# A change to a kernel

A Trainium2 kernel in raw Bass. Each change is traced through the code before it is run; then its result is given, and at the end why.

## The inputs

From the reference program:

~~~python
kernel_name = 'mk_conv_attn_hybrid_d4_conv_nchw512_r4_ca5826'
~~~

The reference program's inputs, by name, type and shape:

~~~text
x: float32 [4, 128, 16, 32]
L0_conv_w_qkv: float32 [128, 384]
L0_conv_b_qkv: float32 [384]
L0_conv_w_out: float32 [128, 128]
L0_conv_b_out: float32 [128]
L0_conv_gamma1: float32 [128]
L0_conv_beta1: float32 [128]
L0_conv_gamma2: float32 [128]
L0_conv_beta2: float32 [128]
L1_conv_Wq: float32 [192, 128]
L1_conv_Wk: float32 [192, 128]
L1_conv_Wv: float32 [128, 128]
L1_conv_Wout: float32 [128, 128]
L1_conv_bout: float32 [128]
L2_attn_in_proj_weight: float32 [384, 128]
L2_attn_in_proj_bias: float32 [384]
L2_attn_out_weight: float32 [128, 128]
L2_attn_out_bias: float32 [128]
L2_ffn_W1: float32 [512, 128]
L2_ffn_b1: float32 [512]
L2_ffn_W2: float32 [512, 512]
L2_ffn_b2: float32 [512]
L2_ffn_W3: float32 [128, 512]
L2_ffn_b3: float32 [128]
L3_attn_Wq: float32 [128, 128]
L3_attn_Wk: float32 [128, 128]
L3_attn_Wv: float32 [128, 128]
L3_attn_Wff1: float32 [128, 128]
L3_attn_bff1: float32 [128]
L3_attn_Wff2: float32 [128, 128]
L3_attn_bff2: float32 [128]
L3_ffn_gate_w: float32 [8, 128]
L3_ffn_base_w1: float32 [8, 256, 128]
L3_ffn_spline_w1: float32 [8, 256, 128, 8]
L3_ffn_scaler_w1: float32 [8, 256, 128]
L3_ffn_base_w2: float32 [8, 256, 128]
L3_ffn_spline_w2: float32 [8, 256, 128, 8]
L3_ffn_scaler_w2: float32 [8, 256, 128]
L3_ffn_base_w3: float32 [8, 128, 256]
L3_ffn_spline_w3: float32 [8, 128, 256, 8]
L3_ffn_scaler_w3: float32 [8, 128, 256]
~~~

## The kernel

This version passes the check below. Parts that the changes do not touch are left out, as marked.

~~~python
from contextlib import ExitStack
import numpy as np
import concourse.bass as bass
from concourse import mybir
F32 = mybir.dt.float32
BF16 = mybir.dt.bfloat16
F16 = mybir.dt.float16
ALU = mybir.AluOpType
ACT = mybir.ActivationFunctionType
AX = mybir.AxisListType
B = 4
C = 128
S = 512
# ... lines 14 to 19 left out
KH = HID // P
# ... lines 21 to 27 left out
STEPS = S - 1
DT = 1.0 / STEPS
# ... lines 30 to 32 left out
UN = 73
# ... lines 34 to 37 left out
class Signals:
    def __init__(self, nc, stage):
        self.nc, self.stage, self.sem, self.per, self.n = nc, stage, {}, {}, {}
    def add(self, **per):
        for name, k in per.items():
            self.sem[name] = self.nc.alloc_semaphore(name=f"{self.stage}_{name}")
            self.per[name], self.n[name] = k, 0
# ... lines 45 to 47 left out
    def seq(self, eng, ins, name, i=None):
        self.up(ins, name)
        self.wait(eng, name, self.n[name], i)
    def wait(self, eng, name, n, i=None):
        if i is None:
            if n > 0:
                eng.wait_ge(self.sem[name], n)
        elif self.per[name]:
            eng.wait_ge(self.sem[name], i * self.per[name] + n)
# ... lines 57 to 61 left out
    sg.up(pe.matmul(mean_ps, ones, src, start=True, stop=True), "ln_mean")
    sg.wait(pe, "ln_sq", k, i)
    sg.up(pe.matmul(var_ps, ones, sq, start=True, stop=True), "ln_var")
# ... lines 65 to 68 left out
    sg.up(act.activation(sd, var_ps, ACT.Sqrt, bias=eps), "ln_sd")
def layer_norm_dve(dve, sg, src, xc, sd, mean_ps, dst, k, i, gamma=None, beta=None):
# ... lines 71 to 79 left out
def inverse_root_act(act, sg, sd, var_ps, eps, var_sig, n, done):
    sg.wait(act, var_sig, n)
    sg.up(act.activation(sd, var_ps, ACT.Sqrt, bias=eps), done)
def global_attention(nc, t):
    UNITS, TASKS = HEADS * QT, 2 * B
    GROUPS = 4
    with ExitStack() as ctx:
        def sb(name, shape, dt=F32):
            return ctx.enter_context(nc.sbuf_tensor(name, shape, dt))
        def ps(name):
            return ctx.enter_context(nc.psum_tensor(name, [P, S], F32))
        sg = Signals(nc, "global")
        sg.add(ga_loads=0, ga_loads_sp=0, x_load=0, preset=0, zeros=0, zero_rows=0, ew_load=0, ew_scaled=0, ew_store=0,
               g_stats=0, g_mean=0, g_ps=0, g_means=0, g_dev=0, g_dev2=0, g_var_ps=0, g_sd=0, g_rsd=0, gx=0, small=0,
               n1_mean=0, n1_cent=0, n1_sq=0, n1_var=0, n1_sd=0, n1_rsd=0, n1_mul=0, xn=0,
               q_ps=0, k_ps=0, v_ps=0, qm=0, khat=0, vhat=0, a_ps=0, a_max=0, nm_ps=0, qhat=0, c_ps=0, prob=0, pv=0, o_copy=0,
               sum_ps=0, r_done=0, o_ps=0, o_norm=0, n2_mean=0, n2_cent=0, n2_sq=0, n2_var=0, n2_sd=0, n2_rsd=0, n2_mul=0, on=0,
               out_ps=0, x1_part=0, x1_done=0, x2_done=0, n3_mean=0, n3_cent=0, n3_sq=0, n3_var=0, n3_sd=0, n3_rsd=0, z_done=0)
# ... lines 98 to 104 left out
        rr, oT, on = sb("rr", [P, S]), sb("oT", [P, S]), sb("on", [P, S])
# ... lines 106 to 136 left out
        layer, batch = lambda n: n // B, lambda n: n % B
# ... lines 138 to 164 left out
        def project(n):
            l, b = layer(n), batch(n)
# ... lines 167 to 170 left out
        def _(pe):
# ... lines 172 to 186 left out
            def queries(n):
                x, wq, _, _, ready = project(n)
                sg.wait(pe, ready, batch(n) + 1)
                if n == 0:
                    sg.wait(pe, "n1_sd", B)
                else:
                    sg.wait(pe, "qhat", 2 * n - 2)
                    if n >= 3:
                        sg.wait(pe, "x1_part" if layer(n - 3) == 0 else "x2_done", batch(n - 3) + 1)
                if layer(n):
                    pe.matmul(pM[:], w1qe[:], emb[:], start=True, stop=False)
                sg.up(pe.matmul(pM[:], wq, x[:], start=not layer(n), stop=True), "q_ps")
            def keys(n):
                x, _, wk, _, _ = project(n)
                sg.wait(pe, "qm", 2 * n + 2)
                if layer(n):
                    pe.matmul(pM[:], w1ke[:], emb[:], start=True, stop=False)
                sg.up(pe.matmul(pM[:], wk, x[:], start=not layer(n), stop=True), "k_ps")
            def values(n):
                x, _, _, wv, _ = project(n)
                sg.wait(pe, "khat", 2 * n + 2)
                for j in range(QT):
                    o = pM[:, j * C:(j + 1) * C]
                    ins = pe.matmul(o, x[:, j * P:(j + 1) * P], wv, start=True, stop=bool(layer(n)))
                    if layer(n) == 0:
# ... lines 212 to 250 left out
            def finish(n, u):
                l, b = layer(n), batch(n)
# ... lines 253 to 319 left out
        def _(act):
# ... lines 321 to 330 left out
            def projected(n, name, dst, p):
                l, k = layer(n), 0 if name == "qm" else 2
# ... lines 333 to 360 left out
            for n in range(TASKS + 2):
                for u in range(UNITS):
                    if n >= 2:
                        if u == 1:
                            copy_o(n - 2, 1)
                        elif u == 13 and layer(n - 2) == 0:
                            sg.wait(act, "n2_cent", batch(n - 2) + 1)
                            sg.up(act.activation(sq[0][:], xc[0][:], ACT.Square), "n2_sq")
                        elif u == 16 and layer(n - 2) == 0:
# ... lines 370 to 388 left out
        def _(dve):
            def inverse(x, sig, n, done):
                sg.wait(dve, sig, n)
                sg.up(dve.reciprocal(x, x), done)
# ... lines 393 to 446 left out
            def finish(n, u):
                l, b = layer(n), batch(n)
# ... lines 449 to 468 left out
                    sg.up(dve.tensor_scalar(on[:], xc[0][:], cols[:, 5:6], cols[:, 6:7], ALU.mult, ALU.add), "on")
# ... lines 470 to 514 left out
def batch_attention(nc, t):
    with ExitStack() as ctx:
        def sb(name, shape, dt=F32):
            return ctx.enter_context(nc.sbuf_tensor(name, shape, dt))
        def ps(name):
            return ctx.enter_context(nc.psum_tensor(name, [P, S], F32))
        sg = Signals(nc, "batch")
        sg.add(ba_loads=0, zs_done=1, qkv_ps=B, qkv_done=B, ba_step=4 * B + 6, ba_shift=1, ba_exp=1, attn_done=B, ot_ps=1,
               ot_done=1, proj_ps=1, x3_done=1)
# ... lines 524 to 540 left out
                sg.up(sp.dma_start(dst, src), "ba_loads", 16)
        @block.tensor
        def _(pe):
            sg.wait(pe, "ba_loads", 16 * len(loads))
            with pe.Fori(0, QT) as i:
                sg.wait(pe, "zs_done", 1, i)
                for b in range(B):
                    if b >= 2:
                        sg.wait(pe, "qkv_done", b - 1, i)
                    pe.matmul(pq[b % 2][:, 0:3 * C], zs[:, b, :], w[:], start=True, stop=False)
                    sg.up(pe.matmul(pq[b % 2][:, 0:3 * C], one[:], brow[:], start=False, stop=True), "qkv_ps")
                for b in range(B):
                    sg.wait(pe, "attn_done", b + 1, i)
                    ins = pe.transpose(pt[:, b * P:(b + 1) * P], o[:, b, :], t.ident[:])
                sg.up(ins, "ot_ps")
                sg.wait(pe, "ot_done", 1, i)
                sg.up(pe.matmul(pp[:], wo[:], oT[:].rearrange("p b n -> p (b n)"), start=True, stop=True), "proj_ps")
        @block.scalar
        def _(act):
            with act.Fori(0, QT) as i:
                for b in range(B):
                    sg.wait(act, "qkv_ps", b + 1, i)
                    sg.up(act.activation(qkv[:, b, :], pq[b % 2][:, 0:3 * C], ACT.Copy), "qkv_done")
                sg.wait(act, "ba_shift", 1, i)
                sg.up(act.activation(sc[:], sc[:], ACT.Exp, scale=DH ** -0.5), "ba_exp")
                sg.wait(act, "ot_ps", 1, i)
                sg.up(act.activation(oT[:].rearrange("p b n -> p (b n)"), pt[:], ACT.Copy), "ot_done")
        @block.vector
        def _(dve):
            with dve.Fori(0, QT) as i:
                tile = lambda x: x[:, :, bass.ds(i * P, P)]
                sg.seq(dve, dve.tensor_scalar(zs[:], tile(t.z), 0.0, None, ALU.add), "zs_done", i)
                sg.wait(dve, "qkv_done", B, i)
                keys, values = qkv[:, :, C:2 * C], qkv[:, :, 2 * C:3 * C]
                cube = prod[:].rearrange("p (b c) -> p b c", b=B)
                for b in range(B):
                    query = qkv[:, b:b + 1, 0:C].to_broadcast([P, B, C])
                    sg.seq(dve, dve.tensor_tensor(cube, query, keys, ALU.mult), "ba_step", i)
                    sg.seq(dve, dve.tensor_reduce(sc[:, b].rearrange("p k h -> p (k h)"),
                                                  prod[:].rearrange("p (g d) -> p g d", d=DH), AX.X, ALU.add), "ba_step", i)
                bykey = sc[:].rearrange("p b k h -> p b h k")
                sg.seq(dve, dve.tensor_reduce(mx[:], bykey, AX.X, ALU.max), "ba_step", i)
                for b in range(B):
                    ins = dve.tensor_tensor(sc[:, b], sc[:, b], mx[:, b:b + 1, :].to_broadcast([P, B, HEADS]), ALU.subtract)
                    if b < B - 1:
                        sg.seq(dve, ins, "ba_step", i)
                sg.seq(dve, ins, "ba_shift", i)
                sg.wait(dve, "ba_exp", 1, i)
                sg.seq(dve, dve.tensor_reduce(rs[:], bykey, AX.X, ALU.add), "ba_step", i)
                sg.seq(dve, dve.reciprocal(rs[:], rs[:]), "ba_step", i)
                for b in range(B):
                    sg.seq(dve, dve.tensor_tensor(prod[:].rearrange("p (k h d) -> p k h d", k=B, h=HEADS),
                                                  values.rearrange("p k (h d) -> p k h d", d=DH),
                                                  sc[:, b].rearrange("p k (h o) -> p k h o", o=1).to_broadcast([P, B, HEADS, DH]),
                                                  ALU.mult), "ba_step", i)
                    sg.seq(dve, dve.tensor_reduce(o[:, b, :], prod[:].rearrange("p (k c) -> p c k", k=B), AX.X, ALU.add), "ba_step", i)
                    ob = o[:, b, :].rearrange("p (h d) -> p h d", d=DH)
                    sg.seq(dve, dve.tensor_tensor(ob, ob, rs[:, b, :].rearrange("p (h o) -> p h o", o=1).to_broadcast([P, HEADS, DH]),
                                                  ALU.mult), "attn_done", i)
                sg.wait(dve, "proj_ps", 1, i)
                sg.seq(dve, dve.scalar_tensor_tensor(out=tile(t.x3), in0=pp[:].rearrange("p (b n) -> p b n", b=B), scalar=bo[:, 0:1],
                                                     in1=tile(t.x2), op0=ALU.add, op1=ALU.add), "x3_done", i)
        for name in sg.per:
            if sg.per[name]:
                sg.check(name)
def flow(nc, t):
    NV = KH * B
    GROUPS = [(0, 1), (2, 3)]
    G = len(GROUPS)
    LIFT = 4096.0
    BLOCKS = [("h", 1, 1), ("h", 1, 2), ("h", 0, 2), ("h", 0, 1), ("h", 1, 0), ("l", 0, 3), ("h", 0, 0), ("l", 1, 0), ("l", 1, 1),
              ("l", 1, 2), ("l", 0, 0), ("h", 2, 0), ("h", 3, 1), ("l", 0, 1), ("h", 3, 0), ("h", 2, 1), ("l", 2, 0), ("l", 2, 1),
              ("l", 3, 0), ("l", 3, 1), ("l", 1, 3), ("l", 0, 2), ("l", 3, 2), ("h", 3, 2), ("h", 3, 3), ("l", 2, 3), ("l", 2, 2),
              ("h", 2, 2), ("l", 3, 3), ("h", 0, 3), ("h", 2, 3), ("h", 1, 3)]
    with ExitStack() as ctx:
        def sb(name, shape, dt=F32):
            return ctx.enter_context(nc.sbuf_tensor(name, shape, dt))
        sg = Signals(nc, "flow")
        sg.add(fl_loads=0, y_mm=0, y_step=0, y_act=0, w13_ps=0, w13_done=0, v_ps=0, prep=0, part=0, rest=0,
               ones_set=0, wm_ps=0, zeros=0, cleared=0, scales=0, large_set=0, k_ps=0, slope=0, states=0)
# ... lines 621 to 628 stand in the diff
        b1, b2, b3 = sb("b1", [P, KH]), sb("b2", [P, KH]), sb("b3", [P, 1])
        yc, ysq, ysd, y0, b3dt = sb("yc", [P, B]), sb("ysq", [P, B]), sb("ysd", [P, B]), sb("y0", [P, B]), sb("b3dt", [P, 1])
        wb3, hb = sb("wb3", [P, KH]), sb("hb", [P, NV])
        r, y1, b2s, zero = sb("r", [P, 4, NV]), sb("y1", [P, NV]), sb("b2s", [P, NV]), sb("zero", [P, B], F16)
        third, minus, twice, base = sb("third", [P, NV]), sb("minus", [P, NV]), sb("twice", [P, NV]), sb("base", [P, NV])
        wmax, wpow, winv, wdiag = sb("wmax", [P, 2]), sb("wpow", [2, 1]), sb("winv", [2, 1]), sb("wdiag", [2, 4])
        wscale, wup, unscale2, coefs = sb("wscale", [P, 2]), sb("wup", [P, 2]), sb("unscale2", [P, 1]), sb("coefs", [P, 3])
        wtop, large = sb("wtop", [P, 1]), sb("large", [P, 1], mybir.dt.int32)
        COEFS = [c * WLOW / WMAX for c in (DT / 2, DT, DT / 6)]
        H1, H2 = sb("H1", [P, NV, 3], F16), sb("H2", [P, NV, 3], F16)
        h1, h2 = sb("h1", [P, NV, 3]), sb("h2", [P, 4, NV, 3])
        L1, L2 = sb("L1", [P, NV, 3], F16), sb("L2", [P, NV, 3], F16)
        inner, outer, both = sb("inner", [P, NV]), sb("outer", [P, NV]), sb("both", [P, NV])
        hist = sb("hist_h", [P, KH, S, B])
        slope, Y, ones1 = sb("slope_d", [P, S, B]), sb("Y", [P, B, S]), sb("ones1", [P, S])
        raw = ExpertWeights(sb, "f")
        p1, p2 = (ctx.enter_context(nc.psum_tensor(n, [P, KH, S], F32)) for n in ("p1", "p2"))
        pw = [p1[:, n, :] for n in range(2)]
        py, pv = p2[:, 0, :], p2[:, 1, :]
        cols = lambda x, q: x[:, B * q[0]:B * q[-1] + B]
        mb = lambda x: x.rearrange("p (m b) -> p m b", b=B)
        flat = lambda x: x.rearrange("p n s -> p (n s)")
        sums = lambda x: x[:, :, 0:B]
        splits = [(w2f[:], lambda q: W2[:, q]), (w13f[:], lambda q: W13[:, q])]
        a = t.dram
        col = lambda ap: ap.rearrange("(p o) -> p o", o=1)
        loads = [(w1[:], a["ff_w1"]), (w3n[:], a["L2_ffn_W3"]), (w2f[:], a["ff_w2"]), (w3[:], a["ff_w3"]), (b1[:], a["ff_b1"]),
                 (b3[:], col(a["L2_ffn_b3"]))] + [(b2[:, m:m + 1], col(a["L2_ffn_b2"][P * m:P * m + P])) for m in range(KH)]
        block = ctx.enter_context(nc.Block())
        @block.sync
        def _(sp):
            for dst, src in loads:
                sg.up(sp.dma_start(dst, src), "fl_loads", 16)
            for e in range(STEPS // UN):
                raw.load(sp, t.dram, e, sg, "ew_load")
                sg.wait(sp, "ew_scaled", e + 1)
                raw.store(sp, t, e, sg, "ew_store")
                sg.wait(sp, "ew_store", 16 * ExpertWeights.STORES * (e + 1))
        @block.gpsimd
        def _(pool):
            sg.up(pool.memset(ones1[:], 1.0), "ones_set")
            sg.up(pool.memset(minus[:], -4.0 / 3.0), "ones_set")
            sg.up(pool.memset(hist[:, :, STEPS:S, :], 0.0), "ones_set")
            sg.up(pool.memset(zero[:], 0.0), "zeros")
            for x in (H1, H2):
                sg.up(pool.memset(x[:, :, 1], LIFT), "zeros")
                sg.up(pool.memset(x[:, :, 2], 0.0), "zeros")
            sg.up(pool.memset(h1[:, :, 1], 0.0), "zeros")
            sg.up(pool.memset(h1[:, :, 2], -1.0), "zeros")
            for e in range(4):
                sg.up(pool.memset(h2[:, e, :, 1], 0.0), "zeros")
# ... lines 680 to 710 stand in the diff
                terms = [(W[:, q, k, P * m:P * m + P], H[:, columns, 0]) for q in range(NP)] if part == "h" else [
                    (WD[:, k, P * m:P * m + P], L[:, columns, 1])]
                for n, (weights, x) in enumerate(terms):
                    ins = pe.matmul(out[:, m, 0:B], weights, x, start=False, stop=(left[m] == 0 and n == len(terms) - 1), skip_group_check=True)
                if owed and all(left[c] == 0 for c in owed[0]):
                    sg.up(ins, done)
                    owed.pop(0)
            assert not owed
        @block.tensor
        def _(pe):
            sg.wait(pe, "fl_loads", 16 * len(loads))
            sg.up(pe.matmul(py[:, 0:B], t.ones[:], t.x3[:, :, 0], start=True, stop=True), "y_mm")
            sg.wait(pe, "y_act", 1)
            sg.up(pe.matmul(py[:, 0:B], t.ones[:], ysq[:], start=True, stop=True), "y_mm")
            for k in range(KH):
                if k >= 2:
                    sg.wait(pe, "w13_done", k - 1)
                sg.up(pe.matmul(pw[k % 2], w3n[:, P * k:P * k + P], w1[:], start=True, stop=True), "w13_ps")
            sg.wait(pe, "y_step", 3)
            for m in range(KH):
                pe.matmul(pv[:, B * m:B * m + B], w1[:, P * m:P * m + P], y0[:], start=True, stop=True)
            for m in range(KH):
                ins = pe.matmul(pv[:, NV + m:NV + m + 1], w1[:, P * m:P * m + P], b3[:], start=True, stop=True)
            sg.up(ins, "v_ps")
            sg.wait(pe, "scales", 2)
            sg.up(pe.transpose(py[0:2, :P], wmax[:], t.ident[:]), "wm_ps")
            sg.wait(pe, "scales", 8)
            sg.up(pe.matmul(py[:, 0:4], t.ones[0:2, :], wdiag[:], start=True, stop=True), "wm_ps")
            sg.wait(pe, "rest", 2)
            sg.wait(pe, "zeros", 1)
            for x in (p1, p2):
                for m in range(KH):
# ... lines 743 to 754 stand in the diff
                if j >= 2:
                    sg.wait(pe, "slope", j - 1)
                for k in range(KH):
                    ins = pe.matmul(pw[j % 2], w3[:, k, :], hist[:, k, BLK * j:BLK * j + BLK, :].rearrange("p s b -> p (s b)"),
                                    start=(k == 0), stop=(k == KH - 1))
                sg.up(ins, "k_ps")
        @block.scalar
        def _(act):
            sg.wait(act, "y_step", 1)
            sg.up(act.activation(ysq[:], yc[:], ACT.Square), "y_act")
            sg.wait(act, "y_mm", 2)
            sg.up(act.activation(ysd[:], py[:, 0:B], ACT.Sqrt, bias=t.eps[:]), "y_act")
            for k in range(KH):
                sg.wait(act, "w13_ps", k + 1)
                sg.up(act.activation(w13f[:, k, :], pw[k % 2], ACT.Copy), "w13_done")
            sg.wait(act, "w13_done", KH)
            for q in range(NP):
                for n, (full, split) in enumerate(splits):
                    if q:
                        sg.wait(act, "rest", 2 * (q - 1) + n + 1)
                    elif n == 0:
                        sg.wait(act, "scales", 16)
                    sg.up(act.activation(split(q), full, ACT.Copy), "part")
            for n, (wd, whole) in enumerate(((W2D, W2), (W13D, W13))):
                sg.wait(act, "part", n + 1)
                sg.up(act.activation(wd[:], whole[:, 0], ACT.Copy, scale=1.0 / LIFT), "part")
# ... lines 781 to 798 stand in the diff
            is_large = act.value_load(large[0:1, 0:1], min_val=0, max_val=1)
            counted = dict(sg.n)
            with act.If(is_large == 0):
                steps(WLOW / WMAX, COEFS)
            sg.n.update(counted)
            with act.Else():
                steps(unscale2[:, 0:1], [coefs[:, n:n + 1] for n in range(3)])
        @block.vector
        def _(dve):
            sg.wait(dve, "y_mm", 1)
            sg.seq(dve, dve.tensor_tensor(yc[:], t.x3[:, :, 0], py[:, 0:B], ALU.subtract), "y_step")
            sg.wait(dve, "y_act", 2)
            sg.seq(dve, dve.reciprocal(ysd[:], ysd[:]), "y_step")
            sg.seq(dve, dve.tensor_tensor(y0[:], yc[:], ysd[:], ALU.mult), "y_step")
            sg.wait(dve, "v_ps", 1)
            wide = lambda x: x.rearrange("p (m o) -> p m o", o=1).to_broadcast([P, KH, B])
            sg.seq(dve, dve.tensor_copy(wb3[:], pv[:, NV:NV + KH]), "prep")
            sg.seq(dve, dve.tensor_scalar(b3dt[:], b3[:], DT, None, ALU.mult), "prep")
            sg.seq(dve, dve.tensor_tensor(mb(y1[:]), mb(pv[:, 0:NV]), wide(b1[:]), ALU.add), "prep")
            sg.seq(dve, dve.tensor_reduce(wmax[:, 0:1], w2f[:].rearrange("p k n -> p (k n)"), AX.X, ALU.max, apply_absolute_value=True), "scales")
            sg.wait(dve, "w13_done", KH)
            sg.seq(dve, dve.tensor_reduce(wmax[:, 1:2], w13f[:].rearrange("p k n -> p (k n)"), AX.X, ALU.max, apply_absolute_value=True), "scales")
            sg.wait(dve, "wm_ps", 1)
            sg.seq(dve, dve.tensor_reduce(wpow[:], py[0:2, 0:P], AX.X, ALU.max), "scales")
            sg.seq(dve, dve.tensor_scalar(wpow[:], wpow[:], WLOW, None, ALU.max), "scales")
            bits = lambda x: x.bitcast(mybir.dt.int32)
            sg.seq(dve, dve.tensor_scalar(bits(wpow[:]), bits(wpow[:]), 255 << 23, None, ALU.bitwise_and), "scales")
            sg.seq(dve, dve.tensor_scalar(bits(winv[:]), bits(wpow[:]), -1, 254 << 23, ALU.mult, ALU.add), "scales")
            for n, x in enumerate((wpow, winv)):
                sg.seq(dve, dve.tensor_scalar(wdiag[:, 2 * n:2 * n + 2], t.ident[0:2, 0:2], x[:, 0:1], None, ALU.mult), "scales")
            sg.wait(dve, "wm_ps", 2)
            sg.seq(dve, dve.tensor_reduce(wtop[:], py[:, 0:2], AX.X, ALU.max), "prep")
            sg.seq(dve, dve.tensor_scalar(large[:], wtop[:], WLOW / C, None, ALU.is_gt), "large_set")
            sg.seq(dve, dve.tensor_scalar(wscale[:], py[:, 2:4], C * WMAX, None, ALU.mult), "scales")
            sg.seq(dve, dve.tensor_scalar(wup[:], py[:, 2:4], C * WMAX, None, ALU.mult), "scales")
            sg.seq(dve, dve.tensor_scalar(unscale2[:], py[:, 0:1], C / WMAX, None, ALU.mult), "scales")
            for n, c in enumerate((DT / 2, DT, DT / 6)):
                sg.seq(dve, dve.tensor_scalar(coefs[:, n:n + 1], py[:, 1:2], C / WMAX * c, None, ALU.mult), "scales")
            sg.seq(dve, dve.tensor_scalar(mb(hb[:]), wide(wb3[:]), wup[:, 1:2], None, ALU.mult), "prep")
            sg.seq(dve, dve.tensor_scalar(mb(b2s[:]), wide(b2[:]), wup[:, 0:1], None, ALU.mult), "prep")
            for x, n in ((w2f[:], 0), (w13f[:], 1)):
                sg.seq(dve, dve.tensor_scalar(x, x, wscale[:, n:n + 1], None, ALU.mult), "scales")
            for q in range(NP - 1):
                for n, (full, split) in enumerate(splits):
                    sg.wait(dve, "part", 2 * q + n + 1)
# ... lines 844 to 868 stand in the diff
                            if w == 4:
                                dve.wait_ge(sg.sem["ew_load"], i * (16 * ExpertWeights.LOADS) + 16 * ExpertWeights.LOADS)
                            ins = raw.scale_half(dve, (w - 4) // 2, w % 2)
# ... lines 872 to 878 stand in the diff
                sg.wait(dve, "k_ps", j + 1)
                sg.seq(dve, dve.tensor_scalar(slope[:, BLK * j:BLK * j + BLK, :].rearrange("p s b -> p (s b)"), pw[j % 2],
                                              DT / 6, b3dt[:, 0:1], ALU.mult, ALU.add), "slope")
            sg.seq(dve, dve.tensor_copy(Y[:, :, 0], y0[:]), "states")
            for b in range(B):
                sg.seq(dve, dve.tensor_tensor_scan(Y[:, b, 1:S], ones1[:, 0:STEPS], slope[:, 0:STEPS, b], y0[:, b:b + 1],
                                                   ALU.mult, ALU.add), "states")
            sg.seq(dve, dve.tensor_tensor(t.x4[:], t.x3[:], Y[:], ALU.add), "states")
        for name in sg.per:
            if sg.per[name]:
                sg.check(name)
class ExpertWeights:
    LOADS, STORES, PARTS = 9, 2, 3 * NB + 2
    def __init__(self, sb, n):
        self.first, self.second = sb(f"raw12_{n}", [P, 2, NF, FF]), sb(f"raw3_{n}", [P, 2, NF, C])
        self.s12, self.s3 = sb(f"raw_s12_{n}", [P, 2, FF]), sb(f"raw_s3_{n}", [P, 2, C])
    def load(self, eng, dram, e, sg, loaded):
        first, second = self.first, self.second
        whole = lambda n: dram[n][e]
        halves = lambda n: whole(n).rearrange("p (k x) -> p k x", k=2)
        for w in range(2):
            sg.up(eng.dma_start(first[:, w, 0:NB, :].rearrange("p c o -> p (c o)"), whole(f"spline{w + 1}")), loaded, 16)
            sg.up(eng.dma_start(first[:, w, NB, :], whole(f"base{w + 1}")), loaded, 16)
            sg.up(eng.dma_start(self.s12[:, w, :], whole(f"scaler{w + 1}")), loaded, 16)
        sg.up(eng.dma_start(second[:, :, 0:NB, :].rearrange("p k c o -> p k (c o)"), halves("spline3")), loaded, 16)
        sg.up(eng.dma_start(second[:, :, NB, :], halves("base3")), loaded, 16)
        sg.up(eng.dma_start(self.s3[:], halves("scaler3")), loaded, 16)
    def scale(self, dve, n):
        first, second = self.first, self.second
        if n < 2 * NB:
            x = first[:, n % 2, n // 2, :]
            return dve.tensor_tensor(x, x, self.s12[:, n % 2, :], ALU.mult)
        if n < 3 * NB:
            x = second[:, :, n - 2 * NB, :]
            return dve.tensor_tensor(x, x, self.s3[:], ALU.mult)
        x = (first if n == 3 * NB else second)[:, :, NB, :]
        return dve.tensor_scalar(x, x, 0.5, None, ALU.mult)
    def scale_half(self, dve, n, k):
        first, second = self.first, self.second
        if n < 2 * NB:
            x = first[:, n % 2, n // 2, C * k:C * k + C]
            return dve.tensor_tensor(x, x, self.s12[:, n % 2, C * k:C * k + C], ALU.mult)
        if n < 3 * NB:
            x = second[:, k, n - 2 * NB, :]
            return dve.tensor_tensor(x, x, self.s3[:, k, :], ALU.mult)
        x = (first if n == 3 * NB else second)[:, k, NB, :]
        return dve.tensor_scalar(x, x, 0.5, None, ALU.mult)
    def store(self, eng, t, e, sg, stored):
        whole = lambda x: x[e]
        sg.up(eng.dma_start(whole(t.w12_scaled), self.first[:].rearrange("p w c o -> p (w c o)")), stored, 16)
        sg.up(eng.dma_start(whole(t.w3_scaled), self.second[:].rearrange("p k c o -> p (k c o)")), stored, 16)
def window_attention(nc, t):
    with ExitStack() as ctx:
        def sb(name, shape, dt=F32):
            return ctx.enter_context(nc.sbuf_tensor(name, shape, dt))
        def ps(name):
            return ctx.enter_context(nc.psum_tensor(name, [P, S], F32))
        R = DIL
        sg = Signals(nc, "window")
        sg.add(wa_loads=0, vzero=0, xb_done=1, dve_step=3, ln_mean=2, ln_var=2, ln_sq=2, ln_sd=2, ln_cent=2, ln_out=2,
               wq_ps=1, wk_ps=1, wv_ps=1, wq_done=1, wk_done=1, wv_done=1, wqm=HEADS, wscore=HEADS, wmask=HEADS, wmax=2 * HEADS,
               wprob=HEADS, wpadw=HEADS, wsum=3 * HEADS, wnorm=HEADS, wtrans=HEADS, wcopy=HEADS, wpv=HEADS, wo_done=1,
               f_ps=1, f_done=1, g_ps=1, g_done=1, x5_done=1, logit_ps=1, wa_end=3)
        xb, z, xc, sq, sd = (sb("w" + n, [P, S]) for n in ("xb", "z", "xc", "sq", "sd"))
        qT, kT, xa, f, g, x5, z5 = (sb("w" + n, [P, S]) for n in ("qT", "kT", "xa", "f", "g", "x5", "z5"))
        qm = [sb(f"wqm{n}", [P, S]) for n in range(2)]
        V = sb("wV", [P, R, HEADS * VW])
        sc = [sb(f"wsc{n}", [P, R, P]) for n in range(2)]
        PT = [sb(f"wPT{n}", [P, R, P]) for n in range(2)]
        m, padw, rs = ([sb(f"w{name}{n}", [P, R]) for n in range(2)] for name in ("m", "padw", "rs"))
        w = {n: sb("wa_" + n, [P, C]) for n in ("q", "k", "v", "f1", "f2")}
        bias, gate, band, pads = sb("wa_bias", [P, 2]), sb("wa_gate", [P, NE]), sb("wa_band", [P, P]), sb("wa_pads", [P, 2])
        pS, pT, pM = [ps("wpS0"), ps("wpS1")], [ps("wpT0"), ps("wpT1")], [ps(f"wpM{n}") for n in range(3)]
        pO = ps("wpO")
        a = t.dram
        col = lambda ap: ap.rearrange("(p o) -> p o", o=1)
        loads = [(w["q"][:], a["L3_attn_Wq"]), (w["k"][:], a["L3_attn_Wk"]), (w["v"][:], a["L3_attn_Wv"]), (w["f1"][:], a["L3_attn_Wff1"]),
                 (w["f2"][:], a["L3_attn_Wff2"]), (bias[:, 0:1], col(a["L3_attn_bff1"])), (bias[:, 1:2], col(a["L3_attn_bff2"])),
                 (gate[:], a["gate_t"]), (band[:], a["c_band"]), (pads[:], a["c_pads"])]
        res = lambda x, r: x[:, r:S:R]
# ... lines 959 to 1101 left out
def experts(nc, t, out_dram):
# ... lines 1103 to 1107 left out
    with ExitStack() as ctx:
        def sb(name, shape, dt=F32):
            return ctx.enter_context(nc.sbuf_tensor("e_" + name, shape, dt))
        def ps(name):
            return ctx.enter_context(nc.psum_tensor("e_" + name, [P, S], F32))
        sg = Signals(nc, "experts")
# ... lines 1114 to 1117 left out
        sem = sg.sem
# ... lines 1119 to 1357 left out
        def _(dve):
            done = [0]
            def step(ins):
                ins.then_inc(sem["route"], 1)
                done[0] += 1
                dve.wait_ge(sem["route"], done[0])
            wide = lambda x: x.rearrange("p (n o) -> p n o", o=1).to_broadcast([P, NT, NE])
            step(dve.tensor_reduce(gmx[:], lg, AX.X, ALU.max))
            step(dve.tensor_tensor(rank[:], lg, wide(gmx[:]), ALU.subtract))
            dve.wait_ge(sem["route_exp"], 1)
            step(dve.memset(rank[:], 0.0))
            for j in range(NE):
                one = lg[:, :, j:j + 1]
                step(dve.tensor_tensor(tmp[:, :, 0:j + 1], one.to_broadcast([P, NT, j + 1]), lg[:, :, 0:j + 1], ALU.is_gt))
                if j + 1 < NE:
                    step(dve.tensor_tensor(tmp[:, :, j + 1:NE], one.to_broadcast([P, NT, NE - 1 - j]), lg[:, :, j + 1:NE], ALU.is_ge))
                step(dve.tensor_tensor(rank[:], rank[:], tmp[:], ALU.add))
            step(dve.tensor_scalar(tmp[:], rank[:], 2.0, None, ALU.is_lt))
            dve.sem_inc(sem["picked"], 1)
            for j in range(2):
                step(dve.tensor_scalar(pick[:, j], rank[:], float(j), None, ALU.is_equal))
            step(dve.tensor_tensor(gt[:], gt[:], tmp[:], ALU.mult))
            step(dve.tensor_reduce(gmx[:], gt[:], AX.X, ALU.add))
            step(dve.reciprocal(gmx[:], gmx[:]))
            step(dve.tensor_tensor(gt[:], gt[:], wide(gmx[:]), ALU.mult))
            for j in range(2):
                step(dve.tensor_tensor(run[0][:], gt[:], pick[:, j], ALU.mult))
                step(dve.tensor_reduce(gate[:, j], run[0][:], AX.X, ALU.add))
            dve.wait_ge(sem["counted_ps"], 1)
            step(dve.tensor_scalar(cnt[:], pt[:, NT * NE:2 * NT * NE].rearrange("p (n e) -> p n e", e=NE), float(C), None, ALU.mult))
            step(dve.tensor_copy(run[0][:], cnt[:]))
            src = 0
            for by in (1, 2, 4, 8):
                dve.tensor_copy(run[1 - src][:, 0:by], run[src][:, 0:by])
                step(dve.tensor_tensor(run[1 - src][:, by:NT], run[src][:, by:NT], run[src][:, 0:NT - by], ALU.add))
                src = 1 - src
            total = run[src][:, NT - 1, :]
            step(dve.tensor_tensor(over[:], total.rearrange("p (e o) -> p e o", o=1).to_broadcast([P, NE, 8]),
                                   steps[:, 0:8].rearrange("p (o j) -> p o j", o=1).to_broadcast([P, NE, 8]), ALU.is_gt))
            step(dve.tensor_reduce(tiles_of[:], over[:], AX.X, ALU.add))
            step(dve.tensor_copy(ends[0][:], tiles_of[:]))
            at = 0
            for by in (1, 2, 4):
                dve.tensor_copy(ends[1 - at][:, 0:by], ends[at][:, 0:by])
                step(dve.tensor_tensor(ends[1 - at][:, by:NE], ends[at][:, by:NE], ends[at][:, 0:NE - by], ALU.add))
                at = 1 - at
            begins = ends[1 - at]
            step(dve.tensor_tensor(begins[:], ends[at][:], tiles_of[:], ALU.subtract))
            step(dve.tensor_tensor(later[:], begins[:].rearrange("p (o e) -> p o e", o=1).to_broadcast([P, NT_E, NE]),
                                   steps[:, 8:8 + NT_E].rearrange("p (n o) -> p n o", o=1).to_broadcast([P, NT_E, NE]), ALU.is_le))
            step(dve.tensor_reduce(expert_f[:], later[:], AX.X, ALU.add))
            step(dve.tensor_scalar(expert[:], expert_f[:], -1.0, None, ALU.add))
            step(dve.tensor_tensor(run[src][:], run[src][:], cnt[:], ALU.subtract))
            step(dve.scalar_tensor_tensor(out=run[src][:], in0=begins[:].rearrange("p (o e) -> p o e", o=1).to_broadcast([P, NT, NE]),
                                          scalar=float(TILE), in1=run[src][:], op0=ALU.mult, op1=ALU.add))
            step(dve.tensor_tensor(run[src][:], run[src][:], pt[:, 0:NT * NE].rearrange("p (n e) -> p n e", e=NE), ALU.add))
            for j in range(2):
                step(dve.tensor_tensor(run[1 - src][:], run[src][:], pick[:, j], ALU.mult))
                step(dve.tensor_reduce(slot_f[:, j], run[1 - src][:], AX.X, ALU.add))
            step(dve.tensor_copy(slots[:], slot_f[:].rearrange("p j n -> p (j n)")))
# ... lines 1418 to 1485 left out
            for n in range(NT):
                dve.wait_ge(sem[f"gathered{n // QT}"], 16 * 2 * QT)
                dve.tensor_scalar(mix[:, n, :], rows[0][:, n, :], gate[:, 0, n:n + 1], None, ALU.mult).then_inc(sem["route"], 1)
                done[0] += 1
                dve.wait_ge(sem["route"], done[0])
# ... lines 1491 to 1496 left out
def shape_constants():
    f = np.float32
    head = np.arange(C) // DH
    nf, nt, H, W = 16, 16, 16, 32
    ln = np.log2(np.maximum(np.arange(0, H * nf, dtype=f), f(1)))
    ln[0] = -2.0
    ln = (ln.reshape(H, nf).T * np.arange(1, nf + 1, dtype=f)[:, None]).astype(f)
    freq = np.stack([np.cos(ln), np.sin(ln)], axis=1).reshape(2 * nf, H)
    k = np.arange(0, nt, dtype=f) + f(0.5)
    xs = np.arange(0, nt * W, dtype=f).reshape(W, nt).T
    theta = (k[:, None] * xs / f(W * nt) * f(6.283185307179586)).astype(f)
    time = np.stack([np.cos(theta), np.sin(theta)], axis=1).reshape(2 * nt, W)
    emb = np.concatenate([np.repeat(freq, W, axis=1), np.tile(time, (1, H))], axis=0)
# ... lines 1510 to 1532 left out
def conv_attn_hybrid(nc, dram, out_dram):
    t = Stage()
    t.dram = dram
    with ExitStack() as ctx:
        def sb(name, shape):
            return ctx.enter_context(nc.sbuf_tensor(name, shape, F32))
# ... lines 1539 to 1550 left out
def laid_out(x):
# ... lines 1552 to 1561 left out
    for n in (1, 2):
        a[f"spline{n}"] = x[f"L3_ffn_spline_w{n}"].transpose(0, 2, 3, 1).reshape(NE, P, -1)
        a[f"base{n}"] = x[f"L3_ffn_base_w{n}"].transpose(0, 2, 1)
        a[f"scaler{n}"] = x[f"L3_ffn_scaler_w{n}"].transpose(0, 2, 1)
    for n in ("spline", "base", "scaler"):
# ... lines 1567 to 1582 left out
~~~

## The check

Each version is built for the chip and then run in the instruction-level simulator with its race detector on. The run must end, and the outputs must be finite and agree with the reference within bounds. A version can fail by a data race, a semaphore race, a deadlock, NaN or inf, wrong values, a read of memory that it has not written, or a refusal by the build. The simulator fills memory that was never written with NaN and refuses most reads of bytes that still belong to an earlier tile.

## Change 1, to the kernel above

~~~diff
--- before.py
+++ after.py
@@ -621,8 +621,12 @@
         sg.add(ew_load=0, ew_scaled=1, ew_store=0)
         step = dict(u1=4 * G, h1=8 * G, lo1=4 * G, u2=4 * G, h2=8 * G, lo2=4 * G, copied=4, seed1=4, seed2=4, base=6, hsum=3, hist=1)
         sg.add(**{name: UN * k for name, k in step.items()})
-        def wait(eng, name, n, w, i):
-            sg.wait(eng, name, w * step[name] + n, i)
+        sg.add(ready=0, turned=0)
+        def wait(eng, name, n, w):
+            sg.wait(eng, name, w * step[name] + n)
+        def turn(eng):
+            eng.wait_ge(sg.sem["ready"], 2)
+            eng.drain()
         w1, w3n, w2f, w13f, w3 = sb("w1", [P, HID]), sb("w3n", [P, HID]), sb("w2f", [P, KH, HID]), sb("w13f", [P, KH, HID]), sb("w3", [P, KH, C])
         W2, W13 = sb("W2", [P, NP, KH, HID], F16), sb("W13", [P, NP, KH, HID], F16)
         W2D, W13D = sb("W2D", [P, KH, HID], F16), sb("W13D", [P, KH, HID], F16)
@@ -680,31 +684,41 @@
                 sg.up(pool.memset(h2[:, e, :, 2], -1.0), "zeros")
             sg.wait(pool, "ones_set", 3)
             with pool.Fori(0, STEPS // UN) as i:
+                turn(pool)
                 for w in range(UN):
-                    wait(pool, "copied", 1, w, i)
-                    sg.seq(pool, pool.tensor_tensor(third[:], r[:, 3, :], minus[:], ALU.mult), "base", i)
-                    sg.seq(pool, pool.tensor_tensor(third[:], third[:], r[:, 3, :], ALU.add), "base", i)
-                    sg.seq(pool, pool.tensor_tensor(third[:], third[:], hb[:], ALU.add), "base", i)
-                    wait(pool, "copied", 3, w, i)
-                    sg.seq(pool, pool.tensor_tensor(twice[:], r[:, 1, :], r[:, 1, :], ALU.add), "base", i)
-                    sg.seq(pool, pool.tensor_tensor(twice[:], twice[:], r[:, 0, :], ALU.add), "base", i)
+                    wait(pool, "copied", 1, w)
+                    sg.seq(pool, pool.tensor_tensor(third[:], r[:, 3, :], minus[:], ALU.mult), "base")
+                    sg.seq(pool, pool.tensor_tensor(third[:], third[:], r[:, 3, :], ALU.add), "base")
+                    sg.seq(pool, pool.tensor_tensor(third[:], third[:], hb[:], ALU.add), "base")
+                    wait(pool, "copied", 3, w)
+                    sg.seq(pool, pool.tensor_tensor(twice[:], r[:, 1, :], r[:, 1, :], ALU.add), "base")
+                    sg.seq(pool, pool.tensor_tensor(twice[:], twice[:], r[:, 0, :], ALU.add), "base")
                     sg.up(pool.tensor_tensor(base[:], twice[:], third[:], ALU.add), "base")
-                    wait(pool, "h2", 6 * G, w, i)
-                    sg.seq(pool, pool.tensor_tensor(inner[:], h2[:, 1, :, 0], h2[:, 2, :, 0], ALU.add), "hsum", i)
-                    wait(pool, "h2", 8 * G, w, i)
-                    sg.seq(pool, pool.tensor_tensor(outer[:], h2[:, 0, :, 0], h2[:, 3, :, 0], ALU.add), "hsum", i)
-                    sg.seq(pool, pool.tensor_tensor(both[:], inner[:], outer[:], ALU.add), "hsum", i)
+                    wait(pool, "h2", 6 * G, w)
+                    sg.seq(pool, pool.tensor_tensor(inner[:], h2[:, 1, :, 0], h2[:, 2, :, 0], ALU.add), "hsum")
+                    wait(pool, "h2", 8 * G, w)
+                    sg.seq(pool, pool.tensor_tensor(outer[:], h2[:, 0, :, 0], h2[:, 3, :, 0], ALU.add), "hsum")
+                    sg.seq(pool, pool.tensor_tensor(both[:], inner[:], outer[:], ALU.add), "hsum")
                     sg.up(pool.tensor_tensor(hist[:, :, bass.ds(UN * i + w, 1), :].rearrange("p m o b -> p m (o b)"), mb(both[:]),
                                              mb(inner[:]), ALU.add), "hist")
-        def product(pe, i, w, e, out, W, WD, H, L, high, low, done):
+                    if w == 0:
+                        pool.sem_clear(sg.sem["ready"])
+                for name in step:
+                    pool.wait_ge(sg.sem[name], UN * step[name])
+                pool.drain()
+                for name in step:
+                    pool.sem_clear(sg.sem[name])
+                pool.drain().then_inc(sg.sem["ready"], 2)
+                pool.drain().then_inc(sg.sem["turned"], 1)
+        def product(pe, w, e, out, W, WD, H, L, high, low, done):
             left, owed, high_in, low_in = [2 * KH] * KH, list(GROUPS), 0, 0
             for part, k, m in BLOCKS:
                 group = next(n for n, q in enumerate(GROUPS) if k in q) + 1
                 if part == "h" and group > high_in:
-                    wait(pe, high, 2 * (G * e + group) - 1, w, i)
+                    wait(pe, high, 2 * (G * e + group) - 1, w)
                     high_in = group
                 if part == "l" and group > low_in:
-                    wait(pe, low, G * e + group, w, i)
+                    wait(pe, low, G * e + group, w)
                     low_in = group
                 left[m] -= 1
                 columns = slice(B * k, B * k + B)
@@ -743,12 +757,12 @@
                     ins = pe.matmul(x[:, m, 0:B], W2[:, 0, m, 0:P], zero[:], start=True, stop=True)
                 sg.up(ins, "cleared")
             with pe.Fori(0, STEPS // UN) as i:
+                turn(pe)
                 for w in range(UN):
                     for e in range(4):
-                        product(pe, i, w, e, p2, W2, W2D, H1, L1, "h1", "lo1", "u2")
-                        product(pe, i, w, e, p1, W13, W13D, H2, L2, "h2", "lo2", "u1")
-            pe.wait_ge(sg.sem["hist"], STEPS)
-            pe.wait_ge(sg.sem["lo2"], STEPS * step["lo2"])
+                        product(pe, w, e, p2, W2, W2D, H1, L1, "h1", "lo1", "u2")
+                        product(pe, w, e, p1, W13, W13D, H2, L2, "h2", "lo2", "u1")
+            pe.wait_ge(sg.sem["turned"], STEPS // UN)
             sg.wait(pe, "ones_set", 3)
             BLK = S // 4
             for j in range(4):
@@ -781,18 +795,19 @@
             sg.wait(act, "zeros", 5 + 2 + 8)
             def steps(scale, factor):
                 with act.Fori(0, STEPS // UN) as i:
+                    turn(act)
                     for w in range(UN):
                         for e, c in enumerate((2, 0, 0, 1)):
-                            wait(act, "seed2", e + 1, w, i)
+                            wait(act, "seed2", e, w)
                             for n, q in enumerate(GROUPS):
-                                wait(act, "u1", G * e + n + 1, w, i)
+                                wait(act, "u1", G * (e - 1) + n + 1, w)
                                 for x in (H1, h1):
                                     sg.up(act.activation(mb(cols(x[:, :, 0], q)), sums(p1[:, q[0]:q[-1] + 1]), ACT.Tanh, scale=factor[c]), "h1")
                             if e == 0:
-                                wait(act, "hsum", 0, w, i)
-                            wait(act, "seed1", e + 1, w, i)
+                                wait(act, "hsum", 0, w)
+                            wait(act, "seed1", e + 1, w)
                             for n, q in enumerate(GROUPS):
-                                wait(act, "u2", G * e + n + 1, w, i)
+                                wait(act, "u2", G * e + n + 1, w)
                                 for x in (H2[:, :, 0], h2[:, e, :, 0]):
                                     sg.up(act.activation(mb(cols(x, q)), sums(p2[:, q[0]:q[-1] + 1]), ACT.Tanh, scale=scale), "h2")
             sg.wait(act, "large_set", 1)
@@ -844,25 +859,25 @@
                     sg.seq(dve, dve.tensor_tensor(full, full, split(q), ALU.subtract), "rest")
             sg.wait(dve, "part", 2 * NP)
             sg.wait(dve, "cleared", 2)
-            dve.tensor_scalar(sums(p1), mb(y1[:]), wup[:, 1:2], 6.0 / DT, ALU.mult, ALU.mult).then_inc(sg.sem["u1"], G)
-            dve.tensor_copy(sums(p2), mb(b2s[:])).then_inc(sg.sem["seed2"], 1)
-            dve.wait_ge(sg.sem["u1"], G)
+            dve.tensor_scalar(sums(p1), mb(y1[:]), wup[:, 1:2], 6.0 / DT, ALU.mult, ALU.mult).then_inc(sg.sem["ready"], 1)
+            dve.tensor_copy(sums(p2), mb(b2s[:])).then_inc(sg.sem["ready"], 1)
             sg.wait(dve, "zeros", 5 + 2 + 8)
-            def low(H, h, L, layer, e, n, w, i):
-                wait(dve, f"h{layer}", 2 * (G * e + n + 1), w, i)
+            def low(H, h, L, layer, e, n, w):
+                wait(dve, f"h{layer}", 2 * (G * e + n + 1), w)
                 sg.up(dve.tensor_tensor_scan(flat(cols(L, GROUPS[n])), flat(cols(H, GROUPS[n])), flat(cols(h, GROUPS[n])), -1.0, ALU.mult, ALU.add), f"lo{layer}")
             with dve.Fori(0, STEPS // UN) as i:
+                turn(dve)
                 for w in range(UN):
                     for e in range(4):
                         for n in range(G):
-                            low(H1, h1, L1, 1, e, n, w, i)
+                            low(H1, h1, L1, 1, e, n, w)
                         before = r[:, (e + 3) % 4, :]
                         sg.up(dve.tensor_copy(mb(before), sums(p1)), "copied")
-                        wait(dve, "copied", e + 1, w, i)
+                        wait(dve, "copied", e + 1, w)
                         if e < 3:
                             seed = dve.scalar_tensor_tensor(out=sums(p1), in0=mb(r[:, 3, :]), scalar=(1.0 / 3.0, 1.0 / 3.0, 1.0 / 6.0)[e], in1=mb(hb[:]), op0=ALU.mult, op1=ALU.add)
                         else:
-                            wait(dve, "base", 6, w, i)
+                            wait(dve, "base", 6, w)
                             seed = dve.scalar_tensor_tensor(out=sums(p1), in0=mb(r[:, 2, :]), scalar=2.0, in1=mb(base[:]), op0=ALU.mult, op1=ALU.add)
                         sg.up(seed, "seed1")
                         if e == 1 and 4 <= w < 4 + 2 * ExpertWeights.PARTS:
@@ -872,7 +887,7 @@
                             if w == 3 + 2 * ExpertWeights.PARTS:
                                 sg.up(ins, "ew_scaled")
                         for n in range(G):
-                            low(H2, h2[:, e], L2, 2, e, n, w, i)
+                            low(H2, h2[:, e], L2, 2, e, n, w)
                         sg.up(dve.tensor_copy(sums(p2), mb(b2s[:])), "seed2")
             BLK = S // 4
             for j in range(4):
~~~

### Trace

1. Hunks in order.
   - Setup: new semaphores `ready` and `turned` with per 0. `wait` loses `i` and becomes `sg.wait(eng, name, w * step[name] + n)`, an absolute value. `turn` waits for `ready` at 2 and drains.
   - Pool: `turn` at the top, waits without `i`, a clear of `ready` at `w == 0`, then full waits, 12 clears, and increments of `ready` (+2) and `turned` (+1) at the end of each trip.
   - `product` and the PE loop: `turn`; after the loop one wait on `turned` replaces those on `hist` and `lo2`.
   - ACT: `turn`; the `seed2` wait goes from `e + 1` to `e`, and the `u1` wait from `G * e` to `G * (e - 1)`.
   - DVE: the two seeding writes of `p1` and `p2` now increment `ready`, not `u1` and `seed2`; the wait on `u1` goes; `turn` is added.
   - No tile, bank, shape or data index changes.

2. Does removing the seeds' increments leave the counts consistent? Before, `u1` began at G=2 and `seed2` at 1. Now both begin at 0, and the ACT waits drop by exactly 2 and 1.
   - ACT at w=0, e=0: `seed2` 0, `u1` -1 and 0. `sg.wait` emits only `if n > 0`, so nothing is waited for.
   - w=0, e=1: `seed2` 1, `u1` 1 and 2, the two groups PE finished for e=0.
   - w=1, e=0: `seed2` 4, `u1` 7 and 8, the e=3 groups of step 0.
   - w=72, e=3: `seed2` 291, `u1` 576+4+1=581 and 582.

   Each wait names the same event as before.

3. Who orders the first ACT read of `p1` when its wait is skipped? `turn(act)` needs `ready` at 2, and the only increments then are one each from the `p1` and `p2` seeding writes. Both must be complete. `p2` is covered as well, and PE touches it only after `turn(pe)` and an `h1` wait.

4. Is there a cycle at the start? DVE reaches the seeding after `part` and `cleared`. ACT produces `part` before its loop, and PE produces `cleared` before its `turn`. Pool issues its zeros ahead of its `turn`. None of these needs `ready`, so the first turn opens.

5. Do the absolute waits in `sg.seq(..., "base")` hold for seven trips? `n` is the Python count while the body is traced: 1 to 438 for `base` and 1 to 219 for `hsum`. The hardware values return to 0 at each trip's end through `pool.sem_clear(sg.sem[name])`, so trip 1 meets the same range. `sg.check` should still see UN times the constant: `u1` gets 2 per `product` × 4 × 73 = 584 = UN·8, and `seed2` gets 4 × 73 = 292. The direct seeding `then_inc` calls appear outside `sg.up` on both sides of the diff. The body of `check` is not printed.

6. Can `ready` be cleared while some engine has yet to pass its wait on it? Pool clears after `wait(pool, "h2", 8 * G, w)` at w=0, that is `h2` at 16. ACT's `h2` instructions follow `turn(act)`. They need `u2`, which PE increments after `turn(pe)`, and `seed1`, which DVE increments after `turn(dve)`. Pool has passed its own. All four waits precede the clear.

7. Could a fast engine reach its next `turn` with the old 2 still in `ready`? Pool issues the clear before any w=1 `hsum`. ACT at w=2 waits for `hsum` 6, which needs Pool's w=1 sums, later in Pool's program. PE and DVE cannot run past ACT's `h1` and `h2`. The stale 2 is therefore gone long before w=72 ends, and the following 2 comes only from the drain at the end of the trip.

8. Are the 12 clears ordered after every increment? Pool waits for each full count: `u1`, `u2`, `lo1`, `lo2` 584 each; `h1`, `h2` 1168; `copied`, `seed1`, `seed2` 292; `base` 438; `hsum` 219; `hist` 73. Those equal the number of increments per trip, so none can land afterwards. Pool's own `base` and `hist` are waited for as well, so nothing rests on Pool program order.

9. Are the clears ordered after every wait on those names?
   - PE's last waits, on `h2` and `lo2`, stand before the last block, whose matmul increments `u1`. Its `h1` and `lo1` waits precede `u2`.
   - ACT's waits on `seed2` and `u1` precede `h1`; those on `hsum`, `seed1` and `u2` precede `h2`.
   - DVE's `h1` waits precede `lo1`, `copied` and `base` precede `seed1`, and `h2` precedes `lo2`.

   Every waiter is followed on its own engine by an increment that Pool awaits at its full count. No wait is left unwitnessed.

10. Does a skipped wait at w=0 of trip 1 expose a hazard? ACT no longer waits for the earlier trip's `hsum` before overwriting `h2[:, 0]`. Pool has waited for `hsum` 219 before it lifts `ready`. The last DVE copies into `p1` and `p2`, and the ACT reads of those banks, are behind `seed1`, `seed2`, `h1` and `h2` at full count. ACT's first `p1` read in the new trip meets no DVE access, because DVE first waits for `h1`. This matters: the Trainium skill's PSUM page makes two engines in one bank and quadrant an error even for two reads.

11. Is an increment on a drain a sound signal? On the PSUM page, the Trainium skill says that a drain waits for the engine to be idle, unlike a trailing nop. The chain is clears, drain, `ready` += 2, drain, `turned` += 1, on one engine. New increments on the other engines come after `ready`, hence after the clears. Consecutive Pool instructions are not a barrier between its cores; the GPSIMD page warns of this. Dependent Pool operations keep their `sg.seq` waits. `base` and `hist` use `sg.up`, but both are awaited before the turn ends.

12. Does the end of the loop lose an order? 511/73 = 7 trips, so `turned` reaches 7 only after the seventh set of full waits. PE then overwrites `p1` through `pw` and reads `hist`. `hist` is complete by its count of 73 in each trip, and ACT and DVE are finished with `p1`. DVE waits for `k_ps` before reading. The two removed waits are covered.

13. Remaining places. `ew_load` keeps `i`, and `ew_scaled` and `ew_store` are not among the cleared names, so the loads on the sync queue keep their cumulative counts. The ACT branches restore `sg.n`, and each contains the same `turn`. Two more semaphores are allocated; the total over all stages cannot be formed because the experts' list is left out. The existence of `drain` and `sem_clear` on these engines cannot be read from the printed kernel.

14. Weighing. The riskiest new access is the set of 12 clears beside other engines' waits. It is closed by `pool.wait_ge(sg.sem[name], UN * step[name])` together with the fact that every wait is followed by a counted increment. The second risk, the reuse of `ready`, is closed by the `h2` wait and the `hsum` gate on ACT. No fault was found, and the arithmetic is unchanged, so a pass is expected; the residual doubt is in builder calls and detector rules that are not printed.

Verdict before the run: it passes the check (chance of passing: 87 in 100).

### Result

The version passed the check. It also gave the right result on a Trainium2 chip.

## Why change 1 passed

A near version failed with a semaphore race:

~~~text
SemaphoreRace: Activation (I-36718) waits for semaphore $134 flow_ready >= 2 but is not ordered after Pool (I-6237) (cleared it to 0), which can make it false again: on hardware the wait may pass before that, after it, or never.
~~~

From that version to this one:

~~~diff
--- before.py
+++ after.py
@@ -627,4 +627,5 @@
         def turn(eng):
             eng.wait_ge(sg.sem["ready"], 2)
+            eng.drain()
         w1, w3n, w2f, w13f, w3 = sb("w1", [P, HID]), sb("w3n", [P, HID]), sb("w2f", [P, KH, HID]), sb("w13f", [P, KH, HID]), sb("w3", [P, KH, C])
         W2, W13 = sb("W2", [P, NP, KH, HID], F16), sb("W13", [P, NP, KH, HID], F16)
@@ -701,8 +702,10 @@
                     sg.up(pool.tensor_tensor(hist[:, :, bass.ds(UN * i + w, 1), :].rearrange("p m o b -> p m (o b)"), mb(both[:]),
                                              mb(inner[:]), ALU.add), "hist")
+                    if w == 0:
+                        pool.sem_clear(sg.sem["ready"])
                 for name in step:
                     pool.wait_ge(sg.sem[name], UN * step[name])
                 pool.drain()
-                for name in [*step, "ready"]:
+                for name in step:
                     pool.sem_clear(sg.sem[name])
                 pool.drain().then_inc(sg.sem["ready"], 2)
~~~

The risky place is the reuse of `ready`: `eng.wait_ge(sg.sem["ready"], 2)` opens each of the seven trips, so the old 2 must be gone before any engine comes round again.

In the near version Pool cleared `ready` together with the names in `step`, after their full counts. ACT's last counted act in a trip is an `h2` increment. After it nothing holds back ACT's next `turn`, while Pool's clear still waits for the other full counts, so ACT may pass on the stale 2. The message says this: Activation waits for `flow_ready >= 2` unordered after Pool's clear to 0. The pair is ACT's `turn`, its only wait on `ready`, and that end clear, the only one of `ready` in the near version.

Here `if w == 0: pool.sem_clear(sg.sem["ready"])` moves the clear. It follows the wait for `h2` at 16, which ACT, PE and DVE reach only past their own `turn`. At w=2 ACT's `wait(act, "hsum", 0, w)` needs 6, which Pool's w=1 sums supply after the clear; PE and DVE hang on ACT's `h1` and `h2`. So the clear is ordered on both sides.

The rule, that a clear must be ordered with every wait it can make false, comes from the message. This version also adds `eng.drain()` in `turn`; its separate effect is not run.

The trace in hindsight. The forecast was right. Step 7 decided it: it asked about "the old 2 still in `ready`" and closed it with ACT's `hsum` 6 at w=2. Recounted, w=1 needs only 3, met before the clear, so w=2 is indeed the first of ACT's `hsum` waits that comes behind the clear. Step 6 closed the other side at `h2` 16.

Recounted: `u1` 581 and 582 at w=72, e=3; full counts 584, 1168, 292, 438, 219 and 73; seven trips.

Step 5 leaned on the left-out body of `check`; step 13 left the builder calls and the semaphore total open. The pass settles both for the build and simulator, and the chip run gave the right result. The drain inside `turn` was listed but its purpose never examined.

To carry over. When a loop reuses a gate semaphore each trip, check that its clear comes after every engine has passed this trip's gate, and before some later increment that each engine must await ahead of its next pass through the gate.
